# A change to a kernel

A Trainium2 kernel in raw Bass. Each change is traced through the code before it is run; then its result is given, and at the end why.

## The inputs

From the reference program:

~~~python
kernel_name = 'mk_perceiver_d4_seqx_r8_5e0c7f'
~~~

The reference program's inputs, by name, type and shape:

~~~text
x: float32 [128, 32, 128]
ctx_2048: float32 [128, 257, 256]
mask_BxS2_if0: int32 [128, 257]
L0_xattn_W_in: float32 [128, 128]
L0_xattn_b_in: float32 [128]
L0_xattn_g_res: float32 [128]
L0_xattn_g_init: float32 [256]
L0_attn_Wq: float32 [128, 128]
L0_attn_Wk: float32 [128, 32]
L0_attn_Wv: float32 [128, 32]
L0_attn_Wo: float32 [128, 128]
L0_ffn_w_q: float32 [128, 2048]
L0_ffn_bn_gamma: float32 [2048]
L0_ffn_bn_beta: float32 [2048]
L0_ffn_keys: float32 [8, 32, 2, 128]
L0_ffn_down_embed: float32 [1024, 128]
L0_ffn_up_embed: float32 [1024, 128]
L1_xattn_w_qkv: float32 [384, 128]
L1_xattn_w_proj: float32 [128, 128]
L1_xattn_b_proj: float32 [128]
L1_attn_W_in: float32 [128, 512]
L1_attn_conv_w: float32 [256, 1, 4]
L1_attn_W_x: float32 [256, 32]
L1_attn_W_dt: float32 [16, 256]
L1_attn_b_dt: float32 [256]
L1_attn_W_Bp: float32 [16, 256]
L1_attn_D_param: float32 [256]
L1_attn_W_out: float32 [256, 128]
L1_ffn_W_fc: float32 [512, 128]
L1_ffn_ln_w: float32 [512]
L1_ffn_ln_b: float32 [512]
L1_ffn_W_proj: float32 [128, 512]
L2_xattn_Wq: float32 [128, 1024]
L2_xattn_Wkv: float32 [256, 2048]
L2_xattn_null_kv: float32 [2, 64]
L2_xattn_Wout: float32 [1024, 128]
L2_xattn_ln_scale: float32 [128]
L2_xattn_ln_bias: float32 [128]
L2_attn_Wq: float32 [128, 128]
L2_attn_bq: float32 [128]
L2_attn_Wk: float32 [128, 128]
L2_attn_bk: float32 [128]
L2_attn_Wv: float32 [128, 128]
L2_attn_bv: float32 [128]
L2_attn_temperature: float32 [16, 1, 1]
L2_ffn_w1: float32 [512, 128]
L2_ffn_b1: float32 [512]
L2_ffn_w2: float32 [128, 512]
L2_ffn_b2: float32 [128]
L3_xattn_W_in: float32 [128, 128]
L3_xattn_b_in: float32 [128]
L3_xattn_g_res: float32 [128]
L3_xattn_g_init: float32 [256]
L3_attn_Wf: float32 [128, 1, 1]
L3_attn_Wi: float32 [128, 1, 1]
L3_attn_Wh: float32 [128, 1, 1]
L3_ffn_W_lin: float32 [128, 128]
L3_ffn_b_lin: float32 [128]
L3_ffn_gate_w: float32 [8, 128]
L3_ffn_left: float32 [8, 128, 4]
L3_ffn_right: float32 [8, 4, 128]
~~~

## The kernel

This version passes the check below. Parts that the changes do not touch are left out, as marked.

~~~python
from contextlib import ExitStack
import concourse.bass as bass
import numpy as np
from concourse import mybir
F32 = mybir.dt.float32
BF16 = mybir.dt.bfloat16
I32 = mybir.dt.int32
U32 = mybir.dt.uint32
ALU = mybir.AluOpType
ACT = mybir.ActivationFunctionType
X = mybir.AxisListType.X
XY = mybir.AxisListType.XY
ds = bass.ds
B, SEQ, D = 128, 32, 128
CTX, CD = 257, 256
P = 128
BT = P // SEQ
TILES = B * SEQ // P
HEADS = 16
G = 4
LN_EPS = 1e-5
CONST_WIDTHS = dict(ident=P, group=G, head4=G, head=HEADS, mod4=G, quad=G, sel=SEQ, band=SEQ, rope=4 * SEQ, decay=P, iota8=8)
# ... lines 23 to 26 left out
def constants():
    p = np.arange(P)
    c = {}
    c["ident"] = np.eye(P)
# ... lines 31 to 46 left out
    lag = np.where((k >= j) & (k // SEQ == j // SEQ), k - j, 0)
    c["decay"] = np.where((k >= j) & (k // SEQ == j // SEQ), np.exp(np.float64(logp)) * np.exp(-np.float64(dt) * lag), 0.0)
    c["iota8"] = np.broadcast_to(np.arange(8), (P, 8))
    return np.concatenate([c[n].astype(np.float32) for n in CONST_WIDTHS], axis=1)
class Core:
    def __init__(self, nc, dram, ctx):
        self.nc, self.dram, self.sems = nc, dram, []
# ... lines 54 to 57 left out
        self.ones = ctx.enter_context(nc.sbuf_tensor("ones", [P, P], F32))
        self.eps = ctx.enter_context(nc.sbuf_tensor("eps", [P, 1], F32))
        self.half = ctx.enter_context(nc.sbuf_tensor("minus_half", [P, 1], F32))
        self.psum = ctx.enter_context(nc.psum_tensor("psum", [P, 8, 512], F32))
    def c(self, name):
        return self.const[:, CONST_AT[name]:CONST_AT[name] + CONST_WIDTHS[name]]
    def sem(self, name):
        handle = self.nc.alloc_semaphore(name=name)
        self.sems.append(handle)
        return handle
# ... lines 68 to 71 left out
class Front:
    def __init__(self, core, stage, name, S, bank, transposed=True, rms=False, pack=1):
        nc = core.nc
        self.core, self.nc, self.S, self.bank, self.rms, self.pack = core, nc, S, bank, rms, pack
        sb = lambda n, w: stage.enter_context(nc.sbuf_tensor(f"{name}_front_{n}_sb", [P, S, w], F32))
        self.stats, self.mv, self.var, self.rstd = sb("stats", 6), sb("mv", 2), sb("var", 2), sb("rstd", 1)
        self.xn = sb("xn", D)
        if transposed:
            self.xnT = sb("xnT", P)
# ... lines 81 to 87 stand in the diff
            self.nc.vector.bn_stats(self.stats[:, s, :], self.core.x[:, ds(n + s, 1), :])
        dve.drain()
        for s in self.streams(only):
            self.nc.vector.bn_aggr(self.mv[:, s, :], self.stats[:, s, :]).then_inc(self.moments, 1)
    def pool_rstd(self, pool, n, only=None):
        streams = self.streams(only)
        lo, hi, count = streams[0], streams[-1] + 1, len(streams)
        var = self.mv[:, lo:hi, 1:2]
        column = lambda k: self.var[:, lo:hi, k:k + 1]
        spread_s = lambda t: t[:, :].rearrange("p (s a) -> p s a", a=1).to_broadcast([P, count, 1])
        eps, half = spread_s(self.core.eps), spread_s(self.core.half)
        pool.wait_ge(self.moments, n + hi)
        self.nc.gpsimd.tensor_tensor(column(0), var, eps, ALU.add)
        if self.rms:
            pool.drain()
            self.nc.gpsimd.tensor_tensor(column(1), column(0), eps, ALU.mult)
# ... lines 104 to 106 left out
        self.nc.gpsimd.tensor_tensor(self.rstd[:, lo:hi, :], column(0), half, ALU.pow).then_inc(self.rstd_done, count)
    def dve_normalise(self, dve, n, only=None):
        for s in self.streams(only):
            dve.wait_ge(self.rstd_done, n + s + 1)
            self.nc.vector.tensor_scalar(self.xn[:, s, :], self.core.x[:, ds(n + s, 1), :], self.mv[:, s, 0:1],
                                         self.rstd[:, s, :], ALU.subtract, ALU.mult).then_inc(self.normed, 1)
    def pe_transpose(self, pe, n, only=None):
        for s in self.streams(only):
            pe.wait_ge(self.normed, n + s + 1)
            self.nc.tensor.transpose(self.bank(s)[:, 0:P], self.xn[:, s, :],
                                     self.core.c("ident")).then_inc(self.turned, 1)
    def act_copy(self, act, n, only=None):
        for s in self.streams(only)[::self.pack]:
            act.wait_ge(self.turned, n + s + self.pack)
            src = self.core.psum[:, s // self.pack, 0:self.pack * P] if self.pack > 1 else self.bank(s)[:, 0:P]
            self.nc.scalar.copy(self.xnT[:, s:s + self.pack, :],
                                src.rearrange("p (s w) -> p s w", w=P)).then_inc(self.xnT_done, self.pack)
def load(eng, items, sem):
    for dst, src in items:
        eng.dma_start(dst, src).then_inc(sem, 16)
    return 16 * len(items)
def add_to_x(core, t, update):
    return core.nc.vector.tensor_tensor(core.x[:, ds(t, 1), :], core.x[:, ds(t, 1), :], update, ALU.add)
def over_steps(eng, steps, step):
    with eng.Fori(0, steps - 1) as it:
        step(it, True)
    step(steps - 1, False)
def pipelined(eng, width, first, behind, step):
    valid = lambda t: lambda lag: 0 <= t - lag < TILES
    for t in range(first, width):
        step(t, t % width, valid(t))
    with eng.Fori(1, TILES // width - 1) as it:
        for j in range(width):
            step(it * width + j, j, lambda lag: True)
    for t in range(TILES - width, TILES + behind):
        step(t, t % width, valid(t))
def start(core):
    nc, dram = core.nc, core.dram
    LOADS = 4
    with ExitStack() as st:
        sb = lambda n, shape, dt=F32: st.enter_context(nc.sbuf_tensor(f"start_{n}", shape, dt))
        lens_i = sb("lens_i", [B, CTX], I32)
        lens = sb("lens", [B, CTX])
        ends = sb("ends", [B, CTX])
        wrap = sb("wrap", [B, CTX])
# ... lines 152 to 162 left out
        const_in, x_in, lens_in, plug_out, plug_in = (
            core.sem(n) for n in ("const_in", "x_in", "lens_in", "plug_out", "plug_in"))
        plug_done, pos_done, pick_done, scanned, mat_done = (
            core.sem(n) for n in ("plug_done", "pos_done", "pick_done", "scanned", "mat_done"))
        ctx_in = [core.sem(f"ctx_in{q}") for q in range(LOADS)]
        squared, summed_part, summed, rs_done = (core.sem(n) for n in (
            "ctx_squared", "ctx_summed_part", "ctx_summed", "ctx_rs"))
        scratch = nc.dram_tensor("plug_scratch", (B, SEQ), F32).ap()
        block = st.enter_context(nc.Block())
        @block.sync
        def _(sp):
# ... lines 174 to 180 left out
            sp.dma_start(plug_all[:, :], flat.to_broadcast([P, B * SEQ])).then_inc(plug_in, 16)
        @block.gpsimd
        def _(pool):
            pool.wait_ge(const_in, 16)
            nc.gpsimd.memset(core.ones[:, :], 1.0)
            nc.gpsimd.memset(core.half[:, :], -0.5)
            nc.gpsimd.memset(core.eps[:, :], LN_EPS)
# ... lines 188 to 194 left out
        def _(act):
            part = TILES // LOADS
            for q in range(LOADS):
                for b in range(BT):
                    first = q * part * BT + b
                    act.dma_start(raw[b * SEQ:(b + 1) * SEQ, q * part:(q + 1) * part, :],
                                  dram["ctx_2048"][first:(q + 1) * part * BT:BT, 0:SEQ, :].rearrange(
# ... lines 202 to 209 left out
        def _(dve):
# ... lines 211 to 218 left out
            for t in range(SEQ):
                ins = nc.vector.tensor_scalar(hit[:, t, :], ends[:, :], float(t), None, ALU.is_equal)
            then_wait(ins)
            then_wait(nc.vector.tensor_reduce(bound[:, :], hit[:, :, :], X, ALU.max))
# ... lines 223 to 231 left out
            then_wait(nc.vector.tensor_scalar(plug_all[:, :], plug_all[:, :], rowpos[:, :], None, ALU.is_equal))
# ... lines 233 to 252 left out
        def _(pe):
            pe.wait_ge(pick_done, 1)
            pe.wait_ge(const_in, 16)
            for q in range(TILES * P // 512):
                nc.tensor.matmul(core.psum[:, q, :], core.c("decay"),
                                 pick[:, :, :, :].rearrange("p t b s -> p (t b s)")[:, q * 512:q * 512 + 512],
                                 start=True, stop=True).then_inc(scanned, 1)
def depool_cross(core, name):
    nc, dram = core.nc, core.dram
    S, PACK = 8, 4
    with ExitStack() as st:
        sb = lambda n, shape, dt=F32: st.enter_context(nc.sbuf_tensor(f"{name}_{n}", shape, dt))
# ... lines 265 to 271 left out
        front = Front(core, st, name, S, lambda s: core.psum[:, s // PACK, s % PACK * P:s % PACK * P + P], rms=True,
                      pack=PACK)
        out = lambda u: core.psum[:, 2 + u, :].rearrange("p (s d) -> p s d", d=D)
        w_in, w_done, copied, patch_done, x_b_done, out_done, added = (core.sem(f"{name}_{n}") for n in (
            "w_in", "w_done", "copied", "patch_done", "x_b_done", "out_done", "added"))
        block = st.enter_context(nc.Block())
        U = S // PACK
        @block.sync
        def _(sp):
            load(sp, [(w[:, :], dram[f"{name}_W_in_T"]), (g_res[:, :], dram[f"{name}_g_res"]),
                      (b_in[:, :], dram[f"{name}_b_in"].to_broadcast([P, D])),
                      (g_init[:, :], dram[f"{name}_g_init"][:, 0:D].to_broadcast([P, D]))], w_in)
        @block.gpsimd
        def _(pool):
# ... lines 286 to 288 left out
            def step(it, more):
# ... lines 290 to 293 left out
                for u in range(U):
                    pool.wait_ge(added, it * U + u + 1)
# ... lines 296 to 302 left out
        def _(act):
            with act.Fori(0, TILES // S) as it:
                for u in range(U):
                    act.wait_ge(out_done, it * U + u + 1)
                    nc.scalar.copy(mat[:, 4 * u:4 * u + 4, :], core.depool[:, ds(it * S + 4 * u, PACK), :]).then_inc(copied, 1)
                front.act_copy(act, it * S)
# ... lines 309 to 346 left out
def rotary_attention(core, name):
    nc, dram = core.nc, core.dram
    W = 4
    with ExitStack() as st:
        sb = lambda n, shape, dt=F32: st.enter_context(nc.sbuf_tensor(f"{name}_{n}", shape, dt))
# ... lines 352 to 361 left out
        total = sb("total", [P, W, HEADS])
        probT = sb("probT", [P, W, BT, P])
        mixT = sb("mixT", [G * 8, W, G, P])
        bank_a = lambda s: core.psum[:, 2 * s, :]
        bank_b = lambda s: core.psum[:, 2 * s + 1, :]
        front = Front(core, st, name, W, bank_a)
# ... lines 368 to 371 left out
        block = st.enter_context(nc.Block())
        @block.sync
        def _(sp):
            load(sp, [(w_qk[:, :, :], dram[f"{name}_Wqk"]), (w_o[:, :, :], dram[f"{name}_Wo"])], w_in)
            sp.wait_ge(zeroed, 1)
            load(sp, [(w_v[:, g, 8 * g:8 * g + 8], dram[f"{name}_Wv"][:, 8 * g:8 * g + 8]) for g in range(G)], w_in)
        @block.gpsimd
        def _(pool):
# ... lines 380 to 385 left out
            def normalise(t, s):
                pool.wait_ge(summed, t + 1)
                nc.gpsimd.tensor_tensor(prob[:, s, :, :], prob[:, s, :, :], per_row(total[:, s, :]),
                                        ALU.mult).then_inc(normal, 1)
            def step(t, j, live):
                if live(3):
                    normalise(t - 3, (j - 3) % W)
                if live(-1):
                    front.pool_rstd(pool, t + 1 - (j + 1) % W, only=(j + 1) % W)
                if live(1):
                    mask(t - 1, (j - 1) % W)
# ... lines 397 to 399 left out
        def _(act):
            def turn_copy(t, s):
                act.wait_ge(turned, t + 1)
                nc.scalar.copy(probT[:, s, :, :], bank_a(s).rearrange("p (b w) -> p b w", b=BT)).then_inc(probT_done, 1)
            def exp(t, s):
                act.wait_ge(shifted, t + 1)
                nc.scalar.activation(prob[:, s, :, :], prob[:, s, :, :], ACT.Exp).then_inc(exped, 1)
# ... lines 407 to 426 left out
        def _(dve):
# ... lines 428 to 433 left out
            def turn_pairs(t, s):
                dve.wait_ge(projected, t + 1)
                pairs, waves = bank_b(s).rearrange("p (a f w) -> p a f w", a=2, f=2), rope.rearrange("p (a f) w -> p a f w", a=2)
                for part in range(2):
                    one = pairs[:, :, part, :].rearrange("p a (b w) -> p a b w", b=BT)
                    made = prod[:, s, :, :].rearrange("p a (b w) -> p a b w", b=BT) if part else one
# ... lines 440 to 474 left out
        def _(pe):
# ... lines 476 to 490 left out
            def turn(t, s):
                pe.wait_ge(normal, t + 1)
                for b in range(BT):
                    last = nc.tensor.transpose(bank_a(s)[:, b * P:(b + 1) * P],
                                               prob[:, s, b * G:(b + 1) * G, :].rearrange("p g k -> p (g k)"), core.c("ident"))
                last.then_inc(turned, 1)
# ... lines 497 to 503 left out
            def out(t, s):
                pe.wait_ge(mixT_done, t + 1)
                for h in range(G):
                    last = nc.tensor.matmul(bank_a(s)[:, 0:D], mixT[:, s, h, :], w_o[:, h, :], start=(h == 0), stop=(h == G - 1))
                last.then_inc(out_done, 1)
# ... lines 509 to 524 left out
def product_key_experts(core, name):
    nc, dram = core.nc, core.dram
    H, K, TOP, KG = 8, 32, 8, 16
    E = K * K
    with ExitStack() as outer:
        keep = lambda n, shape, dt=F32: outer.enter_context(nc.sbuf_tensor(f"{name}_{n}", shape, dt))
# ... lines 531 to 536 left out
        S, RING = 2, 4
        sb = keep
# ... lines 539 to 541 left out
        best = sb("best", [P, S, H, TOP])
        shift = sb("shift", [P, H, TOP])
        total = sb("total", [P, S, H])
# ... lines 545 to 548 left out
        weight = sb("weight", [P, E])
# ... lines 550 to 558 left out
        front = Front(core, outer, f"{name}2", S, lambda s: core.psum[:, 7, 0:P])
# ... lines 560 to 563 left out
        block = outer.enter_context(nc.Block())
# ... lines 565 to 635 left out
        def _(dve):
# ... lines 637 to 665 left out
            def weigh(t, s):
                dve.wait_ge(used, (t + 1) * H + RING)
                nc.vector.scalar_tensor_tensor(weight[:, :], value[:, s, :], 0.5, pair(2 * s), ALU.mult,
                                               ALU.mult).then_inc(mixed, 1)
# ... lines 670 to 760 left out
def query_keys(core, name, w_sim, b_sim, down, up, experts_in):
    nc, dram = core.nc, core.dram
    S, KG, K = 4, 16, 32
    TOKENS = B * SEQ
    with ExitStack() as st:
        sb = lambda n, shape, dt=F32: st.enter_context(nc.sbuf_tensor(f"{name}_keys_{n}", shape, dt))
# ... lines 767 to 781 left out
        front = Front(core, st, f"{name}1", S, None, transposed=False)
# ... lines 783 to 787 left out
        block = st.enter_context(nc.Block())
        @block.sync
        def _(sp):
            load(sp, [(w_q[:, :], dram[f"{name}_w_q"]), (w_qT[:, :, :], dram[f"{name}_w_q_T"]),
                      (keys[:, :, :], dram[f"{name}_keys"]), (gamma[:, :], dram[f"{name}_gamma"]),
                      (beta[:, :], dram[f"{name}_beta"])], wq_in)
            load(sp, [(down[:, :], dram[f"{name}_down_T"]), (up[:, :, :], dram[f"{name}_up"])], experts_in)
        @block.gpsimd
        def _(pool):
            nc.gpsimd.memset(zeros[:, :], 0.0).then_inc(zeroed, 1)
            nc.gpsimd.memset(halves[:, :], -0.5)
            with pool.Fori(0, TILES // S) as it:
                front.pool_rstd(pool, it * S)
            pool.wait_ge(var_done, 1)
            nc.gpsimd.tensor_tensor(rstd[:, :], var[:, :], halves[:, :], ALU.pow).then_inc(rstd_q, 1)
# ... lines 803 to 848 left out
            nc.tensor.transpose(core.psum[0:1, 0, 0:D], mean[:, :], core.c("ident")).then_inc(row_made, 1)
# ... lines 850 to 871 left out
def context_attention(core, name):
    nc, dram = core.nc, core.dram
    KEYS = CTX + SEQ
    scale = 8 ** -0.5
    with ExitStack() as outer:
        keep = lambda n, shape, dt=F32: outer.enter_context(nc.sbuf_tensor(f"{name}_{n}", shape, dt))
# ... lines 878 to 883 left out
        w_in, v_sent = core.sem(f"{name}_w_in"), core.sem(f"{name}_v_sent")
# ... lines 885 to 892 left out
        total = keep("total", [P, 2, G])
# ... lines 894 to 912 left out
        block = outer.enter_context(nc.Block())
# ... lines 914 to 920 left out
        def behind(t, b, before):
# ... lines 922 to 955 left out
        def _(pool):
# ... lines 957 to 970 left out
            def copy_end(t, b):
                ones = core.ones[:, 0:KEYS - 2 * P].rearrange("p (g w) -> p g w", g=1).to_broadcast([P, G, KEYS - 2 * P])
# ... lines 973 to 987 left out
        def _(act):
            def exps(t, b):
                for g in range(G):
                    act.wait_ge(maxed, (t * BT + b) * G + g + 1)
                    ins = nc.scalar.activation(prob[:, b % 2, g, :], scores(g), ACT.Exp, bias=nmax[:, b % 2, g:g + 1],
                                               accum_out=total[:, b % 2, g:g + 1])
# ... lines 994 to 1043 left out
        def _(pe):
            def score(t, b):
                pe.wait_ge(k_in[b], (t + 1) * 16)
                pe.wait_ge(prepared, t * BT + b + 1)
                for g in range(G):
                    rows = slice(32 * g, 32 * g + 32)
# ... lines 1050 to 1052 left out
            def turn(t, b):
# ... lines 1054 to 1111 left out
def own_qkv(core, name, qT, kT, v, v_rows, v_sent, scale, w_in, w_proj, b_proj):
    nc, dram = core.nc, core.dram
    S, U = 8, 2
    with ExitStack() as st:
        w = st.enter_context(nc.sbuf_tensor(f"{name}_w", [D, 3 * D], F32))
        front = Front(core, st, name, S, lambda s: core.psum[:, s // 4, s % 4 * P:s % 4 * P + P], pack=4)
        made, q_done, kv_done = (core.sem(f"{name}_own_{n}") for n in ("made", "q_done", "kv_done"))
        block = st.enter_context(nc.Block())
        @block.sync
        def _(sp):
            load(sp, [(w[:, :], dram[f"{name}_w_qkv_T"]), (w_proj[:, :], dram[f"{name}_w_proj_T"]),
                      (b_proj[:, :], dram[f"{name}_b_proj"])], w_in)
            for k in range(TILES // 4):
                sp.wait_ge(kv_done, k + 1)
                sp.dma_start(v_rows.rearrange("(t b) n w -> (b n) t w", b=BT)[:, 4 * k:4 * k + 4, :],
                             v[:, 4 * k:4 * k + 4, :]).then_inc(v_sent, 16)
        @block.gpsimd
        def _(pool):
            with pool.Fori(0, TILES // S) as it:
                front.pool_rstd(pool, it * S)
        tiles = lambda t: t.rearrange("p (t w) -> p t w", w=P)
        @block.scalar
        def _(act):
            with act.Fori(0, TILES // S) as it:
                front.act_copy(act, it * S)
                for u in range(U):
                    act.wait_ge(made, it * U + u + 1)
                    nc.scalar.activation(qT[:, ds(it * S + 4 * u, 4), :], tiles(core.psum[:, 2 + u, :]), ACT.Copy,
                                         scale=scale).then_inc(q_done, 1)
        @block.vector
        def _(dve):
            with dve.Fori(0, TILES // S) as it:
                front.dve_moments(dve, it * S)
                front.dve_normalise(dve, it * S)
                for u in range(U):
                    dve.wait_ge(made, it * U + u + 1)
                    nc.vector.tensor_copy(kT[:, ds(it * S + 4 * u, 4), :], tiles(core.psum[:, 4 + u, :]))
                    nc.vector.tensor_copy(v[:, ds(it * S + 4 * u, 4), :], tiles(core.psum[:, 6 + u, :])).then_inc(kv_done, 1)
        @block.tensor
        def _(pe):
            pe.wait_ge(w_in, 48)
            pe.sem_inc(q_done, U)
            with pe.Fori(0, TILES // S) as it:
                front.pe_transpose(pe, it * S)
                for u in range(U):
                    xnT = front.xnT[:, 4 * u:4 * u + 4, :].rearrange("p s w -> p (s w)")
# ... lines 1158 to 1165 left out
def gated_scan(core, name):
    nc, dram = core.nc, core.dram
    W, C, N, R = 4, 2, 512, 16
    STEPS = TILES // W
    TAPS = 4
    TOP = 1.0
    with ExitStack() as st:
        sb = lambda n, shape, dt=F32: st.enter_context(nc.sbuf_tensor(f"{name}_{n}", shape, dt))
        w_in = sb("w_in", [D, 2 * C, P])
# ... lines 1175 to 1188 left out
        xnT = sb("xnT", [D, 2, N])
        x_bank, low_bank = core.psum[:, 0, :], core.psum[:, 1, :]
        u_bank, z_bank, dt_bank = (lambda c, k=k: core.psum[:, k + c, :] for k in (2, 4, 6))
        front = Front(core, st, name, W, lambda s: x_bank[:, s * P:(s + 1) * P], transposed=False)
# ... lines 1193 to 1196 left out
        block = st.enter_context(nc.Block())
# ... lines 1198 to 1222 left out
        def _(act):
            def turn_copy(t):
                act.wait_ge(front.turned, (t + 1) * W)
                nc.scalar.copy(xnT[:, t % 2, :], x_bank).then_inc(front.xnT_done, 1)
# ... lines 1227 to 1242 left out
            def gates(t):
# ... lines 1244 to 1288 left out
            def add(t):
                dve.wait_ge(out_done, t + 1)
                x = core.x[:, t * W:(t + 1) * W, :]
                nc.vector.tensor_tensor(x, x, x_bank.rearrange("p (t w) -> p t w", w=D), ALU.add).then_inc(added, 1)
# ... lines 1293 to 1307 left out
        def _(pe):
# ... lines 1309 to 1314 left out
            def turn(t):
                if t >= 1:
                    pe.wait_ge(front.xnT_done, t)
                if t >= 5:
                    pe.wait_ge(added, t - 4)
                front.pe_transpose(pe, t * W)
# ... lines 1321 to 1330 left out
            def gate(t):
                for c in range(C):
                    nc.tensor.matmul(z_bank(c), w_in[:, C + c, :], xnT[:, t % 2, :], start=True, stop=True).then_inc(z_made, 1)
            def widen(t):
# ... lines 1335 to 1340 left out
                for c in range(C):
                    rows = slice(32 * c, 32 * c + 32)
                    nc.tensor.matmul(dt_bank(c), w_low[rows, :], low[rows, t % 2, :], start=True, stop=True).then_inc(dt_made, 1)
                for c in range(C):
                    rows = slice(64 + 32 * c, 96 + 32 * c)
# ... lines 1346 to 1374 left out
def ternary_ffn(core, name):
    nc, dram = core.nc, core.dram
    S, H = 4, 512
    C = H // P
    with ExitStack() as st:
        sb = lambda n, shape, dt=F32: st.enter_context(nc.sbuf_tensor(f"{name}_{n}", shape, dt))
# ... lines 1381 to 1392 left out
        bank_a = lambda s: core.psum[:, 2 * s, :]
        bank_b = lambda s: core.psum[:, 2 * s + 1, :]
        front = Front(core, st, name, S, bank_a)
# ... lines 1396 to 1399 left out
        block = st.enter_context(nc.Block())
        @block.sync
        def _(sp):
            load(sp, [(w_fc[:, :], dram[f"{name}_W_fc_T"]), (w_proj[:, :, :], dram[f"{name}_W_proj_T"]),
                      (ln_w[:, :], dram[f"{name}_ln_w"]), (ln_b[:, :], dram[f"{name}_ln_b"])], w_in)
# ... lines 1405 to 1506 left out
def wide_context_attention(core, name):
    with ExitStack() as outer:
        keep = lambda n, shape, dt=F32: outer.enter_context(core.nc.sbuf_tensor(f"{name}_{n}", shape, dt))
# ... lines 1510 to 1513 left out
        xnT = keep("xnT", [D, TILES, P])
# ... lines 1515 to 1519 left out
def fold_weights(core, name, m_h, u_h, w_null, v_null, last_rows):
    nc, dram = core.nc, core.dram
    F = 64
    with ExitStack() as st:
        sb = lambda n, shape, dt=F32: st.enter_context(nc.sbuf_tensor(f"{name}_{n}", shape, dt))
# ... lines 1525 to 1528 left out
        rows = sb("rows", [B, HEADS, D])
# ... lines 1530 to 1532 left out
        block = st.enter_context(nc.Block())
# ... lines 1534 to 1555 left out
        def _(dve):
# ... lines 1557 to 1559 left out
            for s in range(2):
                for g in range(2):
                    first = (8 * s + 4 * g) * HEADS + 8 * g + 4 * s
# ... lines 1563 to 1605 left out
    S, U = 8, 2
    with ExitStack() as st:
        front = Front(core, st, name, S, lambda s: core.psum[:, s // 4, s % 4 * P:s % 4 * P + P], transposed=False, pack=4)
        null_made = core.sem(f"{name}_null_tok_made")
        NULL = core.psum[:, 2, :]
        block = st.enter_context(nc.Block())
        @block.gpsimd
        def _(pool):
            with pool.Fori(0, TILES // S) as it:
                front.pool_rstd(pool, it * S)
        @block.scalar
        def _(act):
            with act.Fori(0, TILES // S) as it:
                for u in range(U):
                    act.wait_ge(front.turned, it * S + 4 * u + 4)
                    nc.scalar.copy(xnT[:, ds(it * S + 4 * u, 4), :],
                                   core.psum[:, u, :].rearrange("p (s w) -> p s w", w=P)).then_inc(front.xnT_done, 4)
            act.wait_ge(null_made, 1)
            nc.scalar.copy(null_tok[:, :, :, :], NULL.rearrange("p (t j c) -> p t j c", t=TILES, j=G))
        @block.vector
        def _(dve):
            with dve.Fori(0, TILES // S) as it:
                front.dve_moments(dve, it * S)
                dve.wait_ge(front.xnT_done, it * S + S)
                front.dve_normalise(dve, it * S)
# ... lines 1631 to 1640 left out
def wide_attention(core, name, st, m_h, u_h, v_null, last_rows, xnT, null_tok):
    nc, dram = core.nc, core.dram
    KEYS = CTX + 1
# ... lines 1644 to 1646 left out
    sb = lambda n, shape, dt=F32: st.enter_context(nc.sbuf_tensor(f"{name}_{n}", shape, dt))
# ... lines 1648 to 1654 left out
    total = sb("total", [P, 2, 2])
# ... lines 1656 to 1670 left out
     lastT_done, mixed, mix_out, tail_in, out_done, z_copied, z_done, z_used) = (core.sem(f"{name}_{n}") for n in (
         "ln_in", "zeroed", "q_made", "q_out", "null_first", "null_rest", "scored", "maxed", "exped",
         "scaled", "turned", "probT_done", "lastT_done", "mixed", "mix_out", "tail_in", "out_done", "z_copied",
         "z_done", "z_used"))
    block = st.enter_context(nc.Block())
# ... lines 1676 to 1884 left out
                nc.tensor.transpose(TURNED_TAIL, tail[:, s, :], core.c("ident")).then_inc(turned, 1)
# ... lines 1886 to 1913 left out
def folded_attention(core, name):
    nc, dram = core.nc, core.dram
    W, S = 4, 4
    CH = S * BT
    STEPS = TILES // S
    with ExitStack() as st:
        sb = lambda n, shape, dt=F32: st.enter_context(nc.sbuf_tensor(f"{name}_{n}", shape, dt))
# ... lines 1921 to 1929 left out
        rows = sb("rows", [P, 2, 3, CH, SEQ])
# ... lines 1931 to 1936 left out
        total = sb("total", [P, W, HEADS])
# ... lines 1938 to 1940 left out
        bank_a = lambda s: core.psum[:, 2 * s, :]
        bank_b = lambda s: core.psum[:, 2 * s + 1, :]
        front = Front(core, st, name, W, bank_a)
# ... lines 1944 to 1947 left out
        rows_in, stored, res_stored = ([core.sem(f"{name}_{n}{i}") for i in range(2)] for n in ("rows_in", "stored", "res_stored"))
        block = st.enter_context(nc.Block())
# ... lines 1950 to 2018 left out
            def step(t, j, live):
                if live(1):
                    share_out(t - 1, (j - 1) % W)
                if live(-2):
                    mask(t + 2, (j + 2) % (2 * S), lambda lag: live(lag - 2))
# ... lines 2024 to 2028 left out
        def _(act):
            def turn_copy(t, j, live):
                front.act_copy(act, t - j, only=j)
# ... lines 2032 to 2039 left out
            def exp(t, s):
                act.wait_ge(shifted, t + 1)
                nc.scalar.activation(prob[:, s, :, :], bank_b(s).rearrange("p (a w) -> p a w", w=SEQ),
                                     ACT.Exp).then_inc(exped, 1)
# ... lines 2044 to 2047 left out
            def step(t, j, live):
                if live(-1):
                    spread_q(t + 1, (j + 1) % (2 * S), lambda lag: live(lag - 1))
                if live(3):
                    keep(t - 3, (j - 3) % W)
                if live(0):
                    exp(t, j % W)
# ... lines 2055 to 2098 left out
        def _(pe):
# ... lines 2100 to 2118 left out
            def turn(t, s, live):
# ... lines 2120 to 2134 left out
            def step(t, j, live):
                if live(0):
                    score(t, j, live)
                    turn(t, j, live)
                if live(3):
                    mix(t - 3, (j - 3) % W)
# ... lines 2141 to 2144 left out
def quantised_ffn(core, name):
    nc, dram = core.nc, core.dram
    S, H = 4, 512
    C = H // P
    ROUND = 1.5 * 2.0 ** 23
    with ExitStack() as st:
        sb = lambda n, shape, dt=F32: st.enter_context(nc.sbuf_tensor(f"{name}_{n}", shape, dt))
# ... lines 2152 to 2161 left out
        xn = sb("xn_all", [P, TILES, D])
# ... lines 2163 to 2171 left out
        bank_a = lambda s: core.psum[:, 2 * s, :]
        bank_b = lambda s: core.psum[:, 2 * s + 1, :]
        front = Front(core, st, name, S, bank_a, transposed=False)
# ... lines 2175 to 2178 left out
        block = st.enter_context(nc.Block())
        @block.sync
        def _(sp):
            load(sp, [(w1[:, :], dram[f"{name}_w1_T"]), (w2[:, :, :], dram[f"{name}_w2_T"]),
                      (b12[:, 0:H], dram[f"{name}_b1"].to_broadcast([3, H])),
                      (b12[:, H:H + D], dram[f"{name}_b2"].to_broadcast([3, D]))], w_in)
# ... lines 2185 to 2211 left out
        def _(dve):
# ... lines 2213 to 2247 left out
                nc.vector.tensor_scalar(b_parts[:, i, :], b_parts[:, i, :], core.c("ident")[0:3, i:i + 1], None, ALU.mult)
# ... lines 2249 to 2254 left out
            def round_x(n):
# ... lines 2256 to 2259 left out
                for s in range(S):
                    nc.vector.tensor_scalar(q[:, s, 0:D], xn[:, ds(n + s, 1), :], ROUND, None,
                                            ALU.subtract).then_inc(x_rounded, 1)
            def first_layer(it, more):
                n = it * S
                if more:
                    dve.drain()
                    dve.wait_ge(turned, n + S)
# ... lines 2268 to 2276 left out
            nc.vector.tensor_reduce(peaks[:, 3:4], peak_h[:, :], X, ALU.max).then_inc(peaks_h, 1)
# ... lines 2278 to 2280 left out
            def round_h(n):
# ... lines 2282 to 2285 left out
                for s in range(S):
                    nc.vector.tensor_scalar(q[:, s, :], h[:, ds(n + s, 1), :], ROUND, None,
                                            ALU.subtract).then_inc(h_rounded, 1)
            def second_layer(it, more):
# ... lines 2290 to 2294 left out
                for s in range(S):
                    dve.wait_ge(out_done, n + s + 1)
                    nc.vector.scalar_tensor_tensor(core.x[:, ds(n + s, 1), :], bank_b(s)[:, 0:D], scale[:, 1:2],
                                                   core.x[:, ds(n + s, 1), :], ALU.mult, ALU.add).then_inc(added, 1)
# ... lines 2299 to 2302 left out
        def _(pe):
            pe.wait_ge(w_in, 64)
            pe.sem_inc(gelued, S)
            pe.sem_inc(added, S)
            with pe.Fori(0, TILES // S) as it:
                n = it * S
                for s in range(S):
                    pe.wait_ge(x_rounded, n + s + 1)
                    nc.tensor.transpose(bank_a(s)[:, 0:P], q[:, s, 0:D], core.c("ident")).then_inc(turned, 1)
                for s in range(S):
# ... lines 2313 to 2315 left out
                    nc.tensor.matmul(bank_b(s), ones_b[:, :], bq[:, 0:H], start=False, stop=True).then_inc(wide, 1)
            with pe.Fori(0, TILES // S) as it:
# ... lines 2318 to 2324 left out
                for s in range(S):
                    pe.wait_ge(added, n + s + 1)
# ... lines 2327 to 2331 left out
def min_gru(core, name):
    nc, dram = core.nc, core.dram
    S, U = 8, 2
    N = S // U * P
    with ExitStack() as st:
        sb = lambda n, shape, dt=F32: st.enter_context(nc.sbuf_tensor(f"{name}_{n}", shape, dt))
# ... lines 2338 to 2348 left out
        front = Front(core, st, name, S, bank, pack=4)
        unit = lambda u: front.xnT[:, u * 4:u * 4 + 4, :].rearrange("p s w -> p (s w)")
        (w_in, signed, softs, diffs, gates, states, out_done) = (core.sem(f"{name}_{n}") for n in (
            "w_in", "signed", "softs", "diffs", "gates", "states", "out_done"))
        block = st.enter_context(nc.Block())
        @block.sync
        def _(sp):
            load(sp, [(w[:, :], dram[f"{name}_W"])], w_in)
        @block.gpsimd
        def _(pool):
            with pool.Fori(0, TILES // S) as it:
                front.pool_rstd(pool, it * S)
        @block.scalar
        def _(act):
            act.wait_ge(w_in, 16)
            with act.Fori(0, TILES // S) as it:
                front.act_copy(act, it * S)
# ... lines 2366 to 2371 left out
                for u in range(U):
                    nc.scalar.activation(soft[:, u, :, :], soft[:, u, :, :], ACT.Exp, scale=-1.0)
# ... lines 2374 to 2376 left out
                for u in range(U):
# ... lines 2378 to 2380 left out
                    nc.scalar.activation(i_gate[:, u, :], diff[:, u, :], ACT.Sigmoid).then_inc(gates, 1)
        @block.vector
        def _(dve):
            dve.wait_ge(w_in, 16)
            nc.vector.tensor_scalar(neg[:, :], w[:, :], -1.0, None, ALU.mult)
            def step(it, more):
                n = it * U
                for u in range(U):
                    dve.wait_ge(front.xnT_done, it * S + 4 * u + 4)
# ... lines 2390 to 2392 left out
                if more:
                    front.dve_moments(dve, (it + 1) * S)
                    front.dve_normalise(dve, (it + 1) * S)
# ... lines 2396 to 2400 left out
                for u in range(U):
                    nc.vector.tensor_tensor(diff[:, u, :], soft[:, u, 0, :], soft[:, u, 1, :],
                                            ALU.subtract).then_inc(diffs, 1)
                for u in range(U):
                    dve.wait_ge(gates, n + u + 1)
# ... lines 2406 to 2414 left out
                for u in range(U):
                    dve.wait_ge(out_done, n + u + 1)
                    x = core.x[:, ds(it * S + 4 * u, 4), :]
                    nc.vector.tensor_tensor(x, x, core.psum[:, 4 + u, :].rearrange("p (t w) -> p t w", w=D), ALU.add)
            front.dve_moments(dve, 0)
            front.dve_normalise(dve, 0)
            over_steps(dve, TILES // S, step)
        @block.tensor
        def _(pe):
            with pe.Fori(0, TILES // S) as it:
                front.pe_transpose(pe, it * S)
                for u in range(U):
                    pe.wait_ge(states, it * U + u + 1)
                    for t in range(4):
                        last = nc.tensor.transpose(core.psum[:, 4 + u, t * P:(t + 1) * P],
                                                   state[:, u, t * P:(t + 1) * P], core.c("ident"))
                    last.then_inc(out_done, 1)
# ... lines 2432 to 2484 stand in the diff
                dve.drain()
# ... lines 2486 to 2554 stand in the diff
        start(core)
        for stage in (
            lambda: depool_cross(core, "L0_xattn"),
            lambda: rotary_attention(core, "L0_attn"),
            lambda: product_key_experts(core, "L0_ffn"),
            core.clear_sems,
            lambda: context_attention(core, "L1_xattn"),
            lambda: gated_scan(core, "L1_attn"),
            lambda: ternary_ffn(core, "L1_ffn"),
            core.clear_sems,
            lambda: wide_context_attention(core, "L2_xattn"),
            lambda: folded_attention(core, "L2_attn"),
            lambda: quantised_ffn(core, "L2_ffn"),
            core.clear_sems,
            lambda: depool_cross(core, "L3_xattn"),
            lambda: min_gru(core, "L3_attn"),
# ... lines 2571 to 2577 stand in the diff
    for n in ("L0_xattn", "L3_xattn"):
        a[f"{n}_W_in_T"] = v[f"{n}_W_in"].T
        a[f"{n}_g_res"] = v[f"{n}_g_res"].reshape(D, 1)
        a[f"{n}_b_in"] = v[f"{n}_b_in"].reshape(1, D)
        a[f"{n}_g_init"] = v[f"{n}_g_init"].reshape(1, CD)
    pair = np.arange(D) ^ 1
    wk = np.repeat(v["L0_attn_Wk"].reshape(D, G, 1, 8), G, axis=2).reshape(D, D)
# ... lines 2585 to 2642 left out
    dram = {k: nc.dram_tensor(f"{k}_dram", a.shape, mybir.dt.from_np(a.dtype), kind="ExternalInput").ap()
            for k, a in arrays.items()}
# ... lines 2645 to 2648 left out
~~~

## The check

Each version is built for the chip and then run in the instruction-level simulator with its race detector on. The run must end, and the outputs must be finite and agree with the reference within bounds. A version can fail by a data race, a semaphore race, a deadlock, NaN or inf, wrong values, a read of memory that it has not written, or a refusal by the build. The simulator fills memory that was never written with NaN and refuses most reads of bytes that still belong to an earlier tile.

## Change 1, to the kernel above

~~~diff
--- before.py
+++ after.py
@@ -81,7 +81,9 @@
         self.moments, self.rstd_done, self.normed, self.turned, self.xnT_done = (
             core.sem(f"{name}_front_{n}") for n in ("moments", "rstd_done", "normed", "turned", "xnT_done"))
     def streams(self, only):
-        return range(self.S) if only is None else range(only, only + 1)
+        if only is None:
+            return range(self.S)
+        return only if isinstance(only, range) else range(only, only + 1)
     def dve_moments(self, dve, n, only=None):
         dve.drain()
         for s in self.streams(only):
@@ -2432,53 +2434,95 @@
 def lora_experts(core, name):
     nc, dram = core.nc, core.dram
     S, E, R = 4, 8, 4
+    ER = E * R
+    GROUPS = TILES // S
     with ExitStack() as st:
         sb = lambda n, shape, dt=F32: st.enter_context(nc.sbuf_tensor(f"{name}_{n}", shape, dt))
         w = sb("w", [D, D])
-        w_gate = sb("w_gate", [D, E + E * R])
-        right = sb("right", [E * R, D])
-        b_lin = sb("b_lin", [1, D])
+        w_gate = sb("w_gate", [D, E + ER])
+        right = sb("right", [P, S, D])
+        b_lin = sb("b_lin", [P, D])
+        warm = sb("warm", [P, 1])
         gate = sb("gate", [P, S, E])
         best = sb("best", [P, S, E])
         index = sb("index", [P, S, E], U32)
         index_f = sb("index_f", [P, S, E])
         chosen = sb("chosen", [P, S, 2, E])
         total = sb("total", [P, S, 1])
-        narrow = sb("narrow", [P, S, E, R])
-        narrowT = sb("narrowT", [E * R, S, P])
-        bank_a = lambda s: core.psum[:, 2 * s, :]
-        bank_b = lambda s: core.psum[:, 2 * s + 1, :]
-        front = Front(core, st, name, S, bank_a)
-        (w_in, gated, shifted, exped, weighted, turned, narrowT_done, out_done) = (core.sem(f"{name}_{n}") for n in (
-            "w_in", "gated", "shifted", "exped", "weighted", "turned", "narrowT_done", "out_done"))
+        narrow = sb("narrow", [P, 2, S, ER])
+        narrowT = sb("narrowT", [S * ER, 2, P])
+        turn_bank = lambda v: core.psum[:, 3 * v, :]
+        gates = lambda v: core.psum[:, 3 * v + 1, 0:S * (E + ER)].rearrange("p (s w) -> p s w", s=S)
+        narrow_bank = lambda v: core.psum[:, 3 * v + 1, 256:256 + P]
+        made = lambda v: core.psum[:, 3 * v + 2, :].rearrange("p (s w) -> p s w", s=S)
+        front = Front(core, st, name, 2 * S, lambda s: turn_bank(s // S)[:, s % S * P:(s % S + 1) * P], transposed=False)
+        xnT = sb("xnT", [D, 3, S, P])
+        (zeroed, w_in, biased, xnT_done, gated, shifted, exped, weighted, turned, narrowT_done, out_done, added, stored) = (core.sem(f"{name}_{n}") for n in (
+            "zeroed", "w_in", "biased", "xnT_done", "gated", "shifted", "exped", "weighted", "turned", "narrowT_done", "out_done", "added", "stored"))
         block = st.enter_context(nc.Block())
+        slots = lambda v: range(v * S, (v + 1) * S)
+        def groups(first, behind, step):
+            for g in range(first, GROUPS + behind):
+                step(g, g % 2, lambda lag: 0 <= g - lag < GROUPS)
         @block.sync
         def _(sp):
             load(sp, [(w[:, :], dram[f"{name}_W_lin_T"]), (w_gate[:, :], dram[f"{name}_gate_left"]),
-                      (right[:, :], dram[f"{name}_right"]), (b_lin[:, :], dram[f"{name}_b_lin"])], w_in)
+                      (b_lin[:, :], dram[f"{name}_b_lin"].to_broadcast([P, D]))], w_in)
+            sp.wait_ge(zeroed, 1)
+            load(sp, [(right[s * ER:(s + 1) * ER, s, :], dram[f"{name}_right"]) for s in range(S)], w_in)
+            rows = dram["out"].rearrange("(t p) d -> p t d", p=P)
+            for g in range(GROUPS):
+                sp.wait_ge(added, g + 1)
+                sp.dma_start(rows[:, g * S:(g + 1) * S, :], core.x[:, g * S:(g + 1) * S, :]).then_inc(stored, 16)
+            sp.wait_ge(stored, 16 * GROUPS)
         @block.gpsimd
         def _(pool):
-            with pool.Fori(0, TILES // S) as it:
-                front.pool_rstd(pool, it * S)
+            def step(g, v, live):
+                if live(-2):
+                    front.pool_rstd(pool, g * S + 2 * S - v * S, only=slots(v))
+                if live(0):
+                    x = core.x[:, g * S:(g + 1) * S, :]
+                    pool.wait_ge(front.normed, (g + 1) * S)
+                    nc.gpsimd.tensor_tensor(x, x, b_lin[:, :].rearrange("p (s d) -> p s d", s=1).to_broadcast([P, S, D]),
+                                            ALU.add).then_inc(biased, 1)
+            nc.gpsimd.memset(right[:, :, :], 0.0).then_inc(zeroed, 1)
+            front.pool_rstd(pool, 0, only=slots(0))
+            front.pool_rstd(pool, 0, only=slots(1))
+            pool.wait_ge(w_in, 16 * (3 + S))
+            groups(0, 0, step)
         @block.scalar
         def _(act):
-            with act.Fori(0, TILES // S) as it:
-                n = it * S
-                front.act_copy(act, n)
-                for s in range(S):
-                    act.wait_ge(shifted, n + s + 1)
-                    nc.scalar.activation(gate[:, s, :], gate[:, s, :], ACT.Exp,
-                                         accum_out=total[:, s, :]).then_inc(exped, 1)
-                for s in range(S):
-                    act.wait_ge(turned, n + s + 1)
-                    nc.scalar.copy(narrowT[:, s, :], bank_a(s)[0:E * R, 0:P]).then_inc(narrowT_done, 1)
+            def narrow_copy(g, v):
+                act.wait_ge(turned, g + 1)
+                nc.scalar.copy(narrowT[:, v, :], narrow_bank(v)).then_inc(narrowT_done, 1)
+            def turn_copy(g, v):
+                act.wait_ge(front.turned, (g + 1) * S)
+                if g >= 3:
+                    act.wait_ge(out_done, g - 2)
+                nc.scalar.copy(xnT[:, g % 3, :, :], turn_bank(v).rearrange("p (s w) -> p s w", s=S)).then_inc(xnT_done, 1)
+            def exp(g):
+                act.wait_ge(shifted, g + 1)
+                nc.scalar.activation(gate[:, :, :], gate[:, :, :], ACT.Exp).then_inc(exped, 1)
+            def step(g, v, live):
+                if live(1):
+                    narrow_copy(g - 1, 1 - v)
+                if live(-1):
+                    turn_copy(g + 1, 1 - v)
+                if live(0):
+                    exp(g)
+            nc.scalar.activation(warm[:, :], core.eps[:, :], ACT.Exp)
+            groups(-1, 1, step)
         @block.vector
         def _(dve):
-            def step(it, more):
-                n = it * S
-                for s in range(S):
-                    dve.wait_ge(gated, n + s + 1)
-                    nc.vector.tensor_copy(gate[:, s, :], bank_a(s)[:, P:P + E])
+            def moments(g, v):
+                front.dve_moments(dve, g * S - v * S, only=slots(v))
+            def normalise(g, v, waits):
+                if waits:
+                    dve.wait_ge(front.turned, (g - 1) * S)
+                front.dve_normalise(dve, g * S - v * S, only=slots(v))
+            def choose(g, v):
+                dve.wait_ge(gated, g + 1)
+                nc.vector.tensor_copy(gate[:, :, :], gates(v)[:, :, 0:E])
                 dve.drain()
                 for s in range(S):
                     nc.vector.max(best[:, s, :], gate[:, s, :])
@@ -2486,69 +2530,86 @@
                 for s in range(S):
                     nc.vector.max_index(index[:, s, :], best[:, s, :], gate[:, s, :])
                 dve.drain()
+                nc.vector.tensor_tensor(gate[:, :, :], gate[:, :, :], best[:, :, 0:1].to_broadcast([P, S, E]),
+                                        ALU.subtract).then_inc(shifted, 1)
                 nc.vector.tensor_copy(index_f[:, :, :], index[:, :, :])
-                for s in range(S):
-                    nc.vector.tensor_scalar(gate[:, s, :], gate[:, s, :], best[:, s, 0:1], None,
-                                            ALU.subtract).then_inc(shifted, 1)
-                dve.drain()
-                for s in range(S):
-                    for k in range(2):
-                        nc.vector.tensor_scalar(chosen[:, s, k, :], core.c("iota8"), index_f[:, s, k:k + 1], None,
-                                                ALU.is_equal)
+                dve.drain()
+                nc.vector.tensor_tensor(chosen[:, :, :, :],
+                                        core.c("iota8").rearrange("p (a b e) -> p a b e", a=1, b=1).to_broadcast([P, S, 2, E]),
+                                        index_f[:, :, 0:2].rearrange("p s (k e) -> p s k e", e=1).to_broadcast([P, S, 2, E]),
+                                        ALU.is_equal)
                 dve.drain()
                 nc.vector.tensor_tensor(chosen[:, :, 0, :], chosen[:, :, 0, :], chosen[:, :, 1, :], ALU.add)
-                dve.drain()
-                for s in range(S):
-                    dve.wait_ge(exped, n + s + 1)
-                    nc.vector.reciprocal(total[:, s, :], total[:, s, :])
-                dve.drain()
-                for s in range(S):
-                    nc.vector.scalar_tensor_tensor(gate[:, s, :], gate[:, s, :], total[:, s, :], chosen[:, s, 0, :],
-                                                   ALU.mult, ALU.mult)
-                dve.drain()
-                for s in range(S):
-                    weight = gate[:, s, :].rearrange("p (e r) -> p e r", r=1).to_broadcast([P, E, R])
-                    nc.vector.tensor_tensor(narrow[:, s, :, :],
-                                            bank_a(s)[:, P + E:P + E + E * R].rearrange("p (e r) -> p e r", r=R),
-                                            weight, ALU.mult).then_inc(weighted, 1)
-                if more:
-                    front.dve_moments(dve, n + S)
-                    front.dve_normalise(dve, n + S)
-                for s in range(S):
-                    dve.wait_ge(out_done, n + s + 1)
-                    add_to_x(core, n + s, bank_b(s)[:, 0:D])
-            front.dve_moments(dve, 0)
-            front.dve_normalise(dve, 0)
-            over_steps(dve, TILES // S, step)
+            def weigh(g, v):
+                dve.drain()
+                dve.wait_ge(exped, g + 1)
+                nc.vector.tensor_reduce(total[:, :, 0], gate[:, :, :], X, ALU.add)
+                nc.vector.tensor_tensor(chosen[:, :, 1, :], gate[:, :, :], chosen[:, :, 0, :], ALU.mult)
+                dve.drain()
+                nc.vector.reciprocal(total[:, :, :], total[:, :, :])
+                dve.drain()
+                nc.vector.tensor_tensor(chosen[:, :, 1, :], chosen[:, :, 1, :], total[:, :, :].to_broadcast([P, S, E]), ALU.mult)
+                dve.drain()
+                weight = chosen[:, :, 1, :].rearrange("p s (e r) -> p s e r", r=1).to_broadcast([P, S, E, R])
+                nc.vector.tensor_tensor(narrow[:, v, :, :].rearrange("p s (e r) -> p s e r", r=R),
+                                        gates(v)[:, :, E:E + ER].rearrange("p s (e r) -> p s e r", r=R), weight,
+                                        ALU.mult).then_inc(weighted, 1)
+            def add(g, v):
+                dve.wait_ge(out_done, g + 1)
+                dve.wait_ge(biased, g + 1)
+                x = core.x[:, g * S:(g + 1) * S, :]
+                nc.vector.tensor_tensor(x, x, made(v), ALU.add).then_inc(added, 1)
+            def step(g, v, live):
+                if live(0):
+                    choose(g, v)
+                if live(-2):
+                    moments(g + 2, v)
+                if live(0):
+                    weigh(g, v)
+                if live(-2):
+                    normalise(g + 2, v, True)
+                if live(1):
+                    add(g - 1, 1 - v)
+            moments(0, 0)
+            moments(1, 1)
+            normalise(0, 0, False)
+            normalise(1, 1, False)
+            groups(0, 1, step)
         @block.tensor
         def _(pe):
-            pe.wait_ge(w_in, 64)
-            with pe.Fori(0, TILES // S) as it:
-                n = it * S
-                front.pe_transpose(pe, n)
-                for s in range(S):
-                    pe.wait_ge(front.xnT_done, n + s + 1)
-                    nc.tensor.matmul(bank_a(s)[:, P:P + E + E * R], front.xnT[:, s, :], w_gate[:, :], start=True,
-                                     stop=True).then_inc(gated, 1)
-                for s in range(S):
-                    pe.wait_ge(weighted, n + s + 1)
-                    nc.tensor.transpose(bank_a(s)[0:E * R, 0:P],
-                                        narrow[:, s, :, :].rearrange("p e r -> p (e r)"),
-                                        core.c("ident")).then_inc(turned, 1)
-                for s in range(S):
-                    out = bank_b(s)[:, 0:D]
-                    nc.tensor.matmul(out, front.xnT[:, s, :], w[:, :], start=True, stop=False)
-                    nc.tensor.matmul(out, core.ones[0:1, :], b_lin[:, :], start=False, stop=False)
-                    pe.wait_ge(narrowT_done, n + s + 1)
-                    nc.tensor.matmul(out, narrowT[:, s, :], right[:, :], start=False, stop=True).then_inc(out_done, 1)
-def finish(core):
-    nc = core.nc
-    stored = core.sem("stored")
-    with nc.Block() as block:
-        @block.sync
-        def _(sp):
-            sp.dma_start(core.dram["out"].rearrange("(t p) d -> p t d", p=P), core.x[:, :, :]).then_inc(stored, 16)
-            sp.wait_ge(stored, 16)
+            def turn(g, v):
+                for s in slots(v):
+                    pe.wait_ge(front.normed, g * S - v * S + s + 1)
+                    nc.tensor.transpose(turn_bank(v)[:, s % S * P:(s % S + 1) * P], front.xn[:, s, :],
+                                        core.c("ident")).then_inc(front.turned, 1)
+            def gate_and_left(g, v):
+                pe.wait_ge(xnT_done, g + 1)
+                for s in range(S):
+                    last = nc.tensor.matmul(gates(v)[:, s, :], xnT[:, g % 3, s, :], w_gate[:, :], start=True, stop=True)
+                last.then_inc(gated, 1)
+            def turn_narrow(g, v):
+                pe.wait_ge(weighted, g + 1)
+                nc.tensor.transpose(narrow_bank(v), narrow[:, v, :, :].rearrange("p s r -> p (s r)"),
+                                    core.c("ident")).then_inc(turned, 1)
+            def out(g, v, waits):
+                if waits:
+                    pe.wait_ge(added, g - 1)
+                pe.wait_ge(narrowT_done, g + 1)
+                for s in range(S):
+                    nc.tensor.matmul(made(v)[:, s, :], xnT[:, g % 3, s, :], w[:, :], start=True, stop=False)
+                    last = nc.tensor.matmul(made(v)[:, s, :], narrowT[:, v, :], right[:, s, :], start=False, stop=True)
+                last.then_inc(out_done, 1)
+            def step(g, v, live):
+                if live(1):
+                    turn_narrow(g - 1, 1 - v)
+                if live(-1):
+                    turn(g + 1, 1 - v)
+                if live(1):
+                    out(g - 1, 1 - v, live(3))
+                if live(-1):
+                    gate_and_left(g + 1, 1 - v)
+            pe.wait_ge(w_in, 16 * (3 + S))
+            groups(-1, 1, step)
 def program(nc, dram):
     with ExitStack() as ctx:
         core = Core(nc, dram, ctx)
@@ -2571,7 +2632,6 @@
             lambda: lora_experts(core, "L3_ffn"),
         ):
             stage()
-        finish(core)
 def layouts(v):
     a = {"constants": constants(), "x": v["x"].reshape(B * SEQ, D), "ctx_2048": v["ctx_2048"],
          "mask_BxS2_if0": v["mask_BxS2_if0"]}
~~~

### Trace

1. The diff, hunk by hunk.
- `streams` also accepts a range.
- `lora_experts` is rewritten. `right` becomes `[P, S, D]` and `b_lin` `[P, D]`, `narrow`/`narrowT` get two slots, and `xnT` has three. Banks are 3v (turn), 3v+1 (gates 0:160, narrow 256:384) and 3v+2 (made). Front has 8 streams.
- There are new semaphores, among them `zeroed`, `biased`, `xnT_done`, `added` and `stored`.
- SP broadcasts `b_lin`, loads `right` four times and stores `out` per group.
- Pool zeroes `right` and adds the bias to `x`. ACT, DVE and PE become unrolled pipelines over 8 groups.
- `finish` and its call go.

2. Front counts. TILES = 32, so GROUPS = 8. `pool_rstd(pool, g * S + 2 * S - v * S, only=slots(v))` at g=0, v=0 has n=8, lo=0, hi=4 and waits moments >= 12, which is groups 0 to 2. At g=1, v=1, n=8 and hi=8, so it waits 16. `rstd_done` rises by 4 per group; `dve_normalise` for group 3 (n=8, s=4) waits 13 and reads x tile 12. Indices agree. The prologue uses n=0 for both halves, waiting 4 and 8.

3. Are `mv`, `rstd` or `xn` overwritten early? `moments(g + 2, v)` reuses slots v. DVE earlier waited on `rstd_done` for group g, so Pool has read `mv`, and `dve_moments` opens with a drain after `normalise(g)`. Pool's new `rstd` write waits on the new moments, hence follows that drain. For `xn`, `normalise(g + 2, v, True)` waits `front.turned >= (g+1)*4`, so the transposes of group g are complete. Closed.

4. Loads. Three DMAs give 48. SP then waits `zeroed`, and four more give 112 = 16 * (3 + 4). PE and Pool wait for exactly 112, the total, so no partial count can satisfy them. The Trainium skill's DMA page warns that two DMAs in flight on one semaphore can fill each other's counts; here only the full sum is awaited, so that warning is met. `right[s * 32:(s + 1) * 32, s, :]` lies over the memset rows, ordered by `zeroed`.

5. Turn bank and `xnT`. PE `turn(g+2)` at its step g+1 overwrites bank 3v, read by ACT `turn_copy(g)`; PE already waited `xnT_done >= g+1` in `gate_and_left(g)`. `xnT[:, g % 3]` at g=3 reuses slot 0 and waits `out_done >= 1`, so `out(0)` has read it; at g=7 slot 1 waits 5, covering group 4. Both hold.

6. Can bank 3v+1 collide, holding gates and narrow together? By the skill's PSUM page, two engines on one bank and quadrant collide even at disjoint columns.
- `turn_narrow(g)` waits `weighted`, set by DVE's last read of `gates(v)`.
- ACT reads `narrow_bank(v)` after `turned`.
- PE next writes the bank in `gate_and_left(g+2)` at step g+1. That stands after `out(g)`, which waited `narrowT_done >= g+1`.
- DVE meanwhile reads group g+1 in the other bank.
At the end, PE step 8 performs only `turn_narrow(7, 1)` and `out(7)`. No two engines meet there.

7. `made(v)`. `out(g)` for g=2 runs at step 3 with `live(3)` true and waits `added >= 1`; g=7 runs at step 8 with `live(3)` = 5 in range and waits 6. g=0 and g=1 use fresh banks 2 and 5. Each column block finishes its start/stop pair before the next `start=True` clears the bank's bits, so no open partial sum is lost.

8. `narrow` and `narrowT` reuse. `weigh(g)` writes slot v, last read by `turn_narrow(g-2)`; DVE's `add(g-2)` at step g-1 waited `out_done >= g-1`, which follows it. `narrow_copy(g)` follows `turn_copy(g+1)`, which waits `out_done >= g-1`. For g=7 there is no `turn_copy(8)`. Is slot 1 free of `out(5)`? `turned >= 8` needs `weighted >= 8`, and DVE reached `weigh(7)` after `add(5)` waited `out_done >= 6`. Ordered transitively.

9. The gate chain on DVE. Copy, drain, max, drain, max_index, drain, subtract with `shifted`. The subtract is the last DVE use of `gate` before ACT's Exp. `index_f` is drained before the comparison, the comparison before the pair sum, and `weigh` begins with a drain even at g=6 and 7 where moments is absent. Reduce to reciprocal, reciprocal to multiply, and multiply to `narrow` all have drains. ACT's rewritten `gate` is read after `exped >= g+1`, and `choose(g+1)` overwrites it after the drains in `weigh(g)`.

10. Operands. The comparison uses `[P, 4, 2, 8]`: partition plus three free dimensions, and the final multiply `[P, 4, 8, 4]` also has three. The skill describes the tensor-tensor layout as three 3-D patterns and takes partitions separately, so both fit. The Pool add touches SBUF only. PSUM writes are fp32 by PE. `warm` reads `core.eps`, set in `start`. SBUF growth is a few KiB. Four more semaphores are allocated net; the whole count cannot be formed with `clear_sems` left out.

11. `x` itself. Pool's bias add waits `normed >= (g+1)*4`, so moments and normalise have read the unbiased tiles. DVE's add waits both `out_done` and `biased`. SP's store waits `added >= g+1`, and SP ends at 128 = 16 * 8. `dram["out"]` uses the removed function's layout. Every tile is stored once.

12. Values. `narrow` transposes to rows s*32+r, and `right[:, s, :]` is zero outside rows 32s to 32s+31, so each tile gets only its own low-rank term. The sum of exponentials runs over all 8 experts, as `accum_out` did. Bias enters once.

13. Deadlock. Step -1: PE `turn(0)` needs DVE's prologue, then ACT `turn_copy(0)`, then `gated` 1. Step g: `choose(g)` needs PE step g-1; `moments(g+2)` frees Pool; ACT `narrow_copy(g-1)` and `turn_copy(g+1)` need weights and normals from DVE step g-1, then `exp(g)` frees `weigh(g)`; `add(g-1)` needs PE `out(g-1)`, whose `added` wait is two groups older. Step 8 drains group 7. No cycle appears.

14. The riskiest access is ACT's last `narrowT` write at g=7, closed by `turned >= 8` through DVE's `add(5)`. Next is the shared bank 3v+1, closed by `pe.wait_ge(narrowT_done, g + 1)`. The remaining doubt is the unseen semaphore total and broadcast handling. The forecast is a pass.

Verdict before the run: it passes the check (chance of passing: 87 in 100).

### Result

The version passed the check. It also gave the right result on a Trainium2 chip.

## Why change 1 passed

A near version failed with a data race:

~~~text
RaceCondition: Single-core race (core 0)
WRITE(L3_ffn_front_xnT_sb) without proper synchronization with prior op READ(L3_ffn_front_xnT_sb) which is PE instruction #15189, but this WRITE is only synchronized with PE instructions through #15188.
Prior Instruction I-14267 :  PE Matmult wait:S[L3_ffn_narrowT_done]>=1 out=[dt.float32@psum_set+1024:[[4096, 128], [1, 128]]] in=[dt.float32@L3_ffn_w_set:[[128, 128], [1, 128]], dt.float32@L3_ffn_front_xnT_sb_set:[[1024, 128], [1, 128]]] start_tensor_calc=True stop_tensor_calc=False tile_size=(128, 128) tile_position=(0, 0) 
[cut]
~~~

From that version to this one (the hunks that bear on the fault; 9 others are left out):

~~~diff
--- before.py
+++ after.py
@@ -2456,9 +2456,13 @@
         narrow_bank = lambda v: core.psum[:, 3 * v + 1, 256:256 + P]
         made = lambda v: core.psum[:, 3 * v + 2, :].rearrange("p (s w) -> p s w", s=S)
-        front = Front(core, st, name, 2 * S, lambda s: turn_bank(s // S)[:, s % S * P:(s % S + 1) * P])
-        (zeroed, w_in, biased, gated, shifted, exped, weighted, turned, narrowT_done, out_done, added, stored) = (core.sem(f"{name}_{n}") for n in (
-            "zeroed", "w_in", "biased", "gated", "shifted", "exped", "weighted", "turned", "narrowT_done", "out_done", "added", "stored"))
+        front = Front(core, st, name, 2 * S, lambda s: turn_bank(s // S)[:, s % S * P:(s % S + 1) * P], transposed=False)
+        xnT = sb("xnT", [D, 3, S, P])
+        (zeroed, w_in, biased, xnT_done, gated, shifted, exped, weighted, turned, narrowT_done, out_done, added, stored) = (core.sem(f"{name}_{n}") for n in (
+            "zeroed", "w_in", "biased", "xnT_done", "gated", "shifted", "exped", "weighted", "turned", "narrowT_done", "out_done", "added", "stored"))
         block = st.enter_context(nc.Block())
         slots = lambda v: range(v * S, (v + 1) * S)
+        def groups(first, behind, step):
+            for g in range(first, GROUPS + behind):
+                step(g, g % 2, lambda lag: 0 <= g - lag < GROUPS)
         @block.sync
         def _(sp):
@@ -2494,6 +2498,7 @@
             def turn_copy(g, v):
                 act.wait_ge(front.turned, (g + 1) * S)
-                nc.scalar.copy(front.xnT[:, v * S:(v + 1) * S, :], turn_bank(v).rearrange("p (s w) -> p s w", s=S)).then_inc(
-                    front.xnT_done, S)
+                if g >= 3:
+                    act.wait_ge(out_done, g - 2)
+                nc.scalar.copy(xnT[:, g % 3, :, :], turn_bank(v).rearrange("p (s w) -> p s w", s=S)).then_inc(xnT_done, 1)
             def exp(g):
                 act.wait_ge(shifted, g + 1)
@@ -2578,7 +2584,7 @@
                                         core.c("ident")).then_inc(front.turned, 1)
             def gate_and_left(g, v):
-                pe.wait_ge(front.xnT_done, (g + 1) * S)
-                for s in range(S):
-                    last = nc.tensor.matmul(gates(v)[:, s, :], front.xnT[:, v * S + s, :], w_gate[:, :], start=True, stop=True)
+                pe.wait_ge(xnT_done, g + 1)
+                for s in range(S):
+                    last = nc.tensor.matmul(gates(v)[:, s, :], xnT[:, g % 3, s, :], w_gate[:, :], start=True, stop=True)
                 last.then_inc(gated, 1)
             def turn_narrow(g, v):
@@ -2591,5 +2597,5 @@
                 pe.wait_ge(narrowT_done, g + 1)
                 for s in range(S):
-                    nc.tensor.matmul(made(v)[:, s, :], front.xnT[:, v * S + s, :], w[:, :], start=True, stop=False)
+                    nc.tensor.matmul(made(v)[:, s, :], xnT[:, g % 3, s, :], w[:, :], start=True, stop=False)
                     last = nc.tensor.matmul(made(v)[:, s, :], narrowT[:, v, :], right[:, s, :], start=False, stop=True)
                 last.then_inc(out_done, 1)
~~~

The likeliest break is `xnT` reuse. On PE, `out(g)` reads group g's `xnT` one step after `turn(g + 1)`. In PE's step g the order is `turn_narrow(g - 1)`, `turn(g + 1)`, `out(g - 1)`. ACT's `turn_copy(g + 1)` waits for `front.turned`, which proves nothing about the later `out(g - 1)`.

The near version had two halves, `front.xnT[:, v * S:(v + 1) * S, :]`, so group 2 wrote over group 0. The message fits. The prior read is a PE Matmult with `narrowT_done>=1`, the first of `out(0)`. The write is ordered with PE only through #15188, while the read is #15189. The writer's line is cut, so it is likely ACT's `turn_copy(2)`.

Here `xnT` has three slots, written at `g % 3`. From g = 3, `act.wait_ge(out_done, g - 2)` holds the copy until `out(g - 3)` has finished, the last reader of that slot. At g = 3 it waits for 1, and at g = 7 for 5, covering group 4 in slot 1. Groups 0 to 2 use fresh slots. PE issues `out(g - 3)` in step g - 2, before the step holding `turn(g)`, so the wait adds no cycle.

The deciding rule, that a reused slot whose last reader is on another engine needs a wait covering that reader, comes from the code and the message.

The trace in hindsight. Step 5 decided it: it recomputed the slot reuse and closed it with `out_done` at g = 3 and g = 7. Step 14 names the last `narrowT` write as riskiest, while the near version's run points to `xnT`. That write is indeed ordered: PE issues `turn_narrow(7)` after `out(5)`, besides the path through `add(5)`. Step 10 left the semaphore total open because of left-out lines. The pass settles that, the broadcasts and the memory space for this build. The chip run also gave the right result.

To carry over. When a pipeline moves a buffer's last reader behind the next production step on the same queue, check that the refill's wait covers that reader, with the slot count and the wait offset matching, at the first reuse and the last.
